# A change to a kernel

A Trainium2 kernel in raw Bass. Each change is traced through the code before it is run; then its result is given, and at the end why.

## The inputs

From the reference program:

~~~python
kernel_name = 'mk_prb_d1_jaxref_r4_49d362'
~~~

The reference program's inputs, by name, type and shape:

~~~text
L0_attn_x: float32 [4, 512, 512]
L0_attn_Win: float32 [2048, 512]
L0_attn_Wconv: float32 [1024, 1, 4]
L0_attn_bconv: float32 [1024]
L0_attn_Wx: float32 [160, 1024]
L0_attn_Wdt: float32 [1024, 128]
L0_attn_bdt: float32 [1024]
L0_attn_Wout: float32 [512, 1024]
L0_attn_A_log: float32 [1024, 16]
L0_attn_D: float32 [1024]
L0_ffn_w_gating: float32 [2, 512, 2048]
L0_ffn_w_linear: float32 [2048, 512]
~~~

## The kernel

This version passes the check below. Parts that the changes do not touch are left out, as marked.

~~~python
from contextlib import ExitStack
import concourse.bass as bass
from concourse import mybir
F32 = mybir.dt.float32
F32R = mybir.dt.float32r
BF16 = mybir.dt.bfloat16
FP8 = mybir.dt.float8e4
U8 = mybir.dt.uint8
ALU = mybir.AluOpType
ACT = mybir.ActivationFunctionType
P = 128
B, L, H = 4, 512, 512
DI, N, TAPS, R = 1024, 16, 4, 128
HID = 2048
T = B * L
HT = H // P
LT = L // P
KU = DI // P
EPS = 1e-5
FP8_MAX = 240.0
Z_CAP = 30.0
C_TAP, C_BCONV, C_BDT, C_D, NCOL = 0, 4, 5, 6, 7
CHUNK = 2048
CHUNKS = (2 * H // P * HID + HID // P * H) // CHUNK
CHUNKS_PER_B = CHUNKS // B
NS = 2
G = N // NS
G_AHEAD = G - 2
G_PER_B = G_AHEAD // (B - 1)
SLOTS = 4
WINS = 4
DTS = 4
EARLY = 5
PRODS = 8
M = N - 1
PROD0_ADDED = 8
BANKS = 2
HIDS = (3, 3, 3, 3, 4)
FFN_UNITS, MOST = len(HIDS), max(HIDS)
FFN, FFN_COPIED = (1, 4, 4, 4, 1), (6, 8, 8, 8, 6)
OUT_B, OUT_B_ADDED = (7, 0, 0, 0), (13, 6, 6, 6)
GATE = (11, 11, 11, 11, 11, 10, 11, 9)
OUT_A = {4: 8, 5: 0, 6: 0, 7: 0}
OUT_A_ADDED = {(4, 15): 0, (5, 5): 1, (6, 5): 2, (7, 5): 3}
LIN = {4: (), 5: ((0, 6),), 6: ((1, 4), (2, 8)), 7: ((3, 5),)}
LIN_MADE = {h: k for k in LIN for h, _ in LIN[k]}
LIN_COPIED = {(5, 13): 0, (6, 11): 1, (6, 15): 2, (7, 12): 3}
BACK = 3
def build(nc, x, xT, win_hs, win_gate, wdt, wx, cols, alog, wffn, wout, outT):
    dram = [nc.dram_tensor(name, shape, dt, kind="Internal").ap() for name, shape, dt in (
        ("xnT_d", [B, P, HT * L], F32), ("xn8_d", [B, P, HT * L], U8), ("unit_d", [B * KU, P, 3 * L], F32),
        ("bc_d", [B, 2 * N, L], F32), ("w8_d", [CHUNKS, P, CHUNK], U8))]
    with ExitStack() as both:
        ident = both.enter_context(nc.sbuf_tensor("ident", [P, P], F32))
        neg_a = both.enter_context(nc.sbuf_tensor("neg_a", [P, KU, N], F32))
        b_head = both.enter_context(nc.sbuf_tensor("b_head", [P, G_AHEAD * NS, L], F32))
        c_head = both.enter_context(nc.sbuf_tensor("c_head", [P, G_AHEAD * NS, L], F32))
        unit = both.enter_context(nc.sbuf_tensor("unit", [P, 2, 3, L], F32))
        b_head_loaded = both.enter_context(nc.semaphore("b_head_loaded"))
        c_loaded = [both.enter_context(nc.semaphore(f"c_loaded{g}")) for g in range(G)]
        unit_loaded = [both.enter_context(nc.semaphore(f"unit_loaded{i}")) for i in range(2)]
        ahead = b_head, c_head, unit, b_head_loaded, c_loaded, unit_loaded
        block_a(nc, x, win_hs, wx, wdt, cols, alog, wffn, ident, neg_a, ahead, dram)
        block_b(nc, xT, win_gate, wout, outT, ident, neg_a, ahead, dram)
def block_a(nc, x, win_hs, wx, wdt, cols, alog, wffn, ident, neg_a, ahead, dram):
    xnT_d, xn8_d, unit_d, bc_d, w8_d = dram
    b_head, c_head, unit, b_head_loaded, c_loaded, unit_loaded = ahead
    with ExitStack() as ctx:
        def sb(name, shape, dt=F32):
            return ctx.enter_context(nc.sbuf_tensor(name, shape, dt))
        def ps(name, shape):
            return ctx.enter_context(nc.psum_tensor(name, shape, F32))
        def sem(name):
            return ctx.enter_context(nc.semaphore(name))
        x_rest = c_head
        stats = sb("stats", [P, LT, 6])
        moments = sb("moments", [P, LT, 2])
        vare, sd, rstd, newton = (sb(n, [P, LT]) for n in ("vare", "sd", "rstd", "newton"))
        xnT = sb("xnT", [P, HT, L])
        xnT_hi = sb("xnT_hi", [P, HT, L], F32R)
        xnT_lo = sb("xnT_lo", [P, HT, L], F32R)
        xn8 = sb("xn8", [P, HT, L], U8)
        cols_sb = sb("cols_sb", [P, KU, NCOL])
        win_rest = sb("win_rest", [P, 2, HT * P])
        unit_rows = unit[:, :, :, :].rearrange("p i w l -> p (i w) l")
        xn = unit_rows[:, 0:LT, :]
        win_sb = [unit_rows[:, LT, :], unit_rows[:, LT + 1, :], win_rest[:, 0, :], win_rest[:, 1, :]]
        win_hi = sb("win_hi", [P, KU, HT * P], F32R)
        win_lo = sb("win_lo", [P, KU, HT * P], F32R)
        wx_hi = sb("wx_hi", [P, KU, R + 2 * N], F32R)
        wx_lo = sb("wx_lo", [P, KU, R + 2 * N], F32R)
        wdt_sb = sb("wdt_sb", [P, DI])
        conv = sb("conv", [P, 2, L])
        hs = sb("hs", [P, KU, L])
        hs_hi = sb("hs_hi", [P, 2, L], F32R)
        hs_lo = sb("hs_lo", [P, 2, L], F32R)
        hsd = sb("hsd", [P, 2, L])
        dtin = sb("dtin", [P, L])
        bc = sb("bc", [2 * N, L])
        soft = sb("soft", [P, 3, L])
        dt_du = sb("dt_du", [P, DTS, 2, L])
        wf = sb("wf", [P, CHUNK])
        wx_sb = wf[:, 0:KU * (R + 2 * N)].rearrange("p (k r) -> p k r", k=KU)
        w8 = sb("w8", [P, CHUNK], U8)
        tp = [ps(f"tp{i}", [P, L]) for i in range(2)]
        proj = [ps(f"proj{i}", [P, L]) for i in range(3)]
        dt_ps = ps("dt_ps", [P, L])
        bc_ps = ps("bc_ps", [P, L])
        z_bank = [ps("z_ps", [P, L]), dt_ps, bc_ps]
        ident_zero, ident_ready = sem("ident_zero"), sem("ident_ready")
        const_loaded, wdt_loaded = sem("const_loaded"), sem("wdt_loaded")
        alog_loaded, neg_a_ready = sem("alog_loaded"), sem("neg_a_ready")
        x_loaded, x_rest_loaded = sem("x_loaded"), sem("x_rest_loaded")
        var_ready, sd_ready = sem("var_ready"), sem("sd_ready")
        xn_ready, xn_used = sem("xn_ready"), sem("xn_used")
        tp_ready, xnT_ready, xnT_stored = sem("tp_ready"), sem("xnT_ready"), sem("xnT_stored")
        xn8_stored = sem("xn8_stored")
        wf_loaded, w8_ready, w8_stored = sem("wf_loaded"), sem("w8_ready"), sem("w8_stored")
        win_loaded, win_split = [sem(f"win_loaded{i}") for i in range(WINS)], sem("win_split")
        win_hi_ready, wx_hi_ready, wx_split = sem("win_hi_ready"), sem("wx_hi_ready"), sem("wx_split")
        lo_ready = sem("lo_ready")
        hs_hi_ready, hs_lo_ready, ssm_summed = sem("hs_hi_ready"), sem("hs_lo_ready"), sem("ssm_summed")
        proj_ready, tap_ready, conv_ready, hs_ready = sem("proj_ready"), sem("tap_ready"), sem("conv_ready"), sem("hs_ready")
        hsd_ready, hsd_stored = sem("hsd_ready"), [sem(f"hsd_stored{i}") for i in range(2)]
        ssm_copied, bc_stored = sem("ssm_copied"), sem("bc_stored")
        dt_mm, z_ready, exp_done, soft_ready = sem("dt_mm"), sem("z_ready"), sem("exp_done"), sem("soft_ready")
        dt_ready, du_ready = sem("dt_ready"), sem("du_ready")
        dt_du_stored = [sem(f"dt_du_stored{i}") for i in range(DTS)]
        dve_done = sem("dve_done")
        waited = sem("waited")
        block = ctx.enter_context(nc.Block())
        def row(tensor, n):
            return tensor[bass.ds(n, 1), :, :].rearrange("o p n -> p (o n)")
        def run_batches(eng, body):
            with eng.Fori(0, B - 1) as b:
                body(b, False)
            body(B - 1, True)
        @block.sync
        def _(sp):
            def wait(semaphore, value):
                sp.wait_ge(semaphore, value)
                sp.sem_inc(waited, 1)
            def load_x(b):
                tiles = x_rest[:, (b - 1) * LT:b * LT, :] if b else xn
                sp.dma_start(tiles, x[b * L:(b + 1) * L, :].rearrange("(t p) h -> p t h", p=P)
                             ).then_inc(x_rest_loaded if b else x_loaded, 16)
            def load_chunk(c):
                sp.dma_start(wf[:, :], row(wffn, c)).then_inc(wf_loaded, 16)
            load_x(0)
            for k in range(KU):
                if k == 2:
                    sp.dma_start(cols_sb[:, :, :], cols).then_inc(const_loaded, 16)
                    load_x(1)
                    sp.dma_start(wx_sb, wx).then_inc(const_loaded, 16)
                if k == WINS:
                    load_x(2)
                    load_x(3)
                    sp.dma_start(neg_a[:, :, :], alog).then_inc(alog_loaded, 16)
                if k >= WINS:
                    sp.wait_ge(win_split, k - WINS + 1)
                sp.dma_start(win_sb[k % WINS], win_hs[:, k, :]).then_inc(win_loaded[k % WINS], 16)
            sp.dma_start(wdt_sb[:, :], wdt).then_inc(wdt_loaded, 16)
            sp.wait_ge(wx_split, 1)
            load_chunk(0)
            def body(b, last):
                def chunk(i):
                    c = b * CHUNKS_PER_B + i
                    wait(w8_ready, c + 1)
                    sp.dma_start(row(w8_d, c), w8[:, :]).then_inc(w8_stored, 16)
                    if not (last and i == CHUNKS_PER_B - 1):
                        load_chunk(c + 1)
                if last:
                    for i in range(2):
                        wait(hsd_stored[i], 16 * (B - 1) * (KU // 2) + 16)
                        wait(dt_du_stored[i], 16 * (B - 1) * (KU // DTS) + 16)
                    wait(win_split, KU)
                    wait(xn_used, B)
                wait(xnT_ready, b * HT + HT + 2)
                sp.dma_start(row(xnT_d, b), xnT[:, :, :].rearrange("p k l -> p (k l)")).then_inc(xnT_stored, 16)
                sp.dma_start(row(xn8_d, b), xn8[:, :, :].rearrange("p k l -> p (k l)")).then_inc(xn8_stored, 16)
                for k in range(KU):
                    if k % 3 == 0:
                        chunk(k // 3)
                    wait(hsd_ready, b * KU + k + 2)
                    sp.dma_start(row(unit_d, b * KU + k)[:, 2 * L:3 * L], hsd[:, k % 2, :]).then_inc(hsd_stored[k % 2], 16)
                    if last and k < G_AHEAD:
                        sp.dma_start(c_head[:, k * NS:(k + 1) * NS, :].rearrange("p n l -> p (n l)"),
                                     bc_d[0:1, N + k * NS:N + (k + 1) * NS, :].rearrange("o n l -> o (n l)").broadcast_to([P, NS * L])
                                     ).then_inc(c_loaded[k], 16)
                    elif last:
                        u = k - G_AHEAD
                        sp.dma_start(unit[:, u, :, :].rearrange("p w l -> p (w l)"), row(unit_d, u)).then_inc(unit_loaded[u], 16)
                wait(ssm_copied, b + 1)
                sp.dma_start(row(bc_d, b), bc[:, :]).then_inc(bc_stored, 16)
                if not last:
                    wait(bc_stored, 32)
                    first, states = b * (G_PER_B * NS), G_PER_B * NS
                    sp.dma_start(b_head[:, bass.ds(first, states), :].rearrange("p n l -> p (n l)"),
                                 bc_d[0:1, bass.ds(first, states), :].rearrange("o n l -> o (n l)").broadcast_to([P, states * L])
                                 ).then_inc(b_head_loaded, 16)
                for k in range(KU):
                    wait(du_ready, b * KU + k + 1 + KU)
                    sp.dma_start(row(unit_d, b * KU + k)[:, 0:2 * L], dt_du[:, k % DTS, :, :].rearrange("p w l -> p (w l)")
                                 ).then_inc(dt_du_stored[k % DTS], 16)
            run_batches(sp, body)
            for stored in (xnT_stored, xn8_stored, bc_stored):
                wait(stored, 16 * B + 16)
            wait(w8_stored, 16 * CHUNKS + 16)
            for stored in hsd_stored:
                wait(stored, 16 * B * (KU // 2) + 16)
            for stored in dt_du_stored:
                wait(stored, 16 * B * (KU // DTS) + 16)
        @block.gpsimd
        def _(pool):
            nc.gpsimd.memset(ident[:, :], 0.0).then_inc(ident_zero, 1)
            pool.wait_ge(ident_zero, 1)
            nc.gpsimd.affine_select(out=ident[:, :], in_=ident[:, :], compare_op=ALU.not_equal, fill=1.0,
                                    base=0, pattern=[[-1, P]], channel_multiplier=1).then_inc(ident_ready, 1)
            for k in range(KU):
                pool.wait_ge(win_hi_ready, k + 1)
                nc.gpsimd.tensor_tensor(win_lo[:, k, :], win_sb[k % WINS], win_hi[:, k, :], ALU.subtract).then_inc(win_split, 1)
                if k == WINS:
                    pool.wait_ge(wx_hi_ready, 1)
                    nc.gpsimd.tensor_tensor(wx_lo[:, :, :], wx_sb, wx_hi[:, :, :], ALU.subtract).then_inc(wx_split, 1)
            def body(b, last):
                for k in range(KU):
                    pool.wait_ge(hs_hi_ready, b * KU + k + 1)
                    pool.wait_ge(ssm_summed, b * KU + k + 1)
                    nc.gpsimd.tensor_tensor(hs_lo[:, k % 2, :], hs[:, k, :], hs_hi[:, k % 2, :], ALU.subtract).then_inc(hs_lo_ready, 1)
                for k in range(KU):
                    pool.wait_ge(dt_ready, b * KU + k + 1 + KU)
                    nc.gpsimd.tensor_tensor(dt_du[:, k % DTS, 1, :], dt_du[:, k % DTS, 0, :], hs[:, k, :], ALU.mult).then_inc(du_ready, 1)
            run_batches(pool, body)
        @block.vector
        def _(dve):
            LN_LINKS, CONV_LINKS = 7, TAPS - 2
            links = [0]
            def link(ins):
                links[0] += 1
                ins.then_inc(dve_done, 1)
                dve.wait_ge(dve_done, links[0])
            def statistics(x_tile):
                for t in range(LT):
                    ins = nc.vector.bn_stats(out=stats[:, t, :], in_=x_tile(t))
                link(ins)
                dve.sem_inc(waited, 1)
                for t in range(LT):
                    ins = nc.vector.bn_aggr(out=moments[:, t, :], in_=stats[:, t, :])
                link(ins)
                nc.vector.tensor_scalar(vare[:, :], moments[:, :, 1], EPS, None, ALU.add).then_inc(var_ready, 1)
            def normalise(b, x_tile):
                dve.wait_ge(sd_ready, b + 1)
                link(nc.vector.reciprocal(rstd[:, :], sd[:, :]))
                link(nc.vector.tensor_tensor(newton[:, :], rstd[:, :], rstd[:, :], ALU.mult))
                link(nc.vector.tensor_tensor(newton[:, :], newton[:, :], vare[:, :], ALU.mult))
                link(nc.vector.tensor_scalar(newton[:, :], newton[:, :], -0.5, 1.5, ALU.mult, ALU.add))
                link(nc.vector.tensor_tensor(rstd[:, :], rstd[:, :], newton[:, :], ALU.mult))
                for t in range(LT):
                    ins = nc.vector.tensor_scalar(xn[:, t, :], x_tile(t), moments[:, t, 0:1], rstd[:, t:t + 1],
                                                  ALU.subtract, ALU.mult)
                ins.then_inc(xn_ready, 1)
            def low_tiles(b, first, last):
                for h in range(first, last):
                    dve.wait_ge(xnT_ready, b * HT + h + 1 + 2)
                    nc.vector.tensor_tensor(xnT_lo[:, h, :], xnT[:, h, :], xnT_hi[:, h, :], ALU.subtract).then_inc(lo_ready, 1)
# ... lines 266 to 275 left out
            def convolve(b, k):
                dve.wait_ge(tap_ready, b * KU + k + 1)
                for back in range(1, TAPS):
                    ins = nc.vector.scalar_tensor_tensor(
                        out=conv[:, k % 2, back:L], in0=proj[k % 3][:, 0:L - back],
                        scalar=cols_sb[:, k, C_TAP + TAPS - 1 - back:C_TAP + TAPS - back],
                        in1=conv[:, k % 2, back:L], op0=ALU.mult, op1=ALU.add)
                    if back < TAPS - 1:
                        link(ins)
                ins.then_inc(conv_ready, 1)
# ... lines 286 to 289 left out
            def body(b, last):
                def next_tile(t):
                    return x_rest[:, bass.ds(b * LT + t, 1), :].rearrange("p o h -> p (o h)")
                links[0] = b * (LN_LINKS + KU * CONV_LINKS) + LN_LINKS + CONV_LINKS
                for k in range(KU):
                    if k > 0:
                        convolve(b, k)
                    if k == 2 and not last:
                        statistics(next_tile)
                    if k == 3 and not last:
                        dve.wait_ge(xn_used, b + 1)
                        normalise(b + 1, next_tile)
                    if k in (1, 4, 7):
                        c = b * CHUNKS_PER_B + k // 3
                        dve.wait_ge(wf_loaded, c * 16 + 16)
                        dve.wait_ge(w8_stored, c * 16 + 16)
                        dve.sem_inc(waited, 1)
                        nc.vector.tensor_scalar(w8[:, :].bitcast(FP8), wf[:, :], FP8_MAX, -FP8_MAX,
                                                ALU.min, ALU.max, saturate=False).then_inc(w8_ready, 1)
                if not last:
                    low_tiles(b + 1, 0, HT - 1)
                def capped(k):
                    dve.wait_ge(dt_mm, b * KU + k + 1)
                    if k >= 3:
                        dve.wait_ge(dt_ready, b * KU + k - 2 + KU)
                    nc.vector.tensor_scalar(soft[:, k % 3, :], z_bank[k % 3][:, :], cols_sb[:, k, C_BDT:C_BDT + 1], Z_CAP,
                                            ALU.add, ALU.min).then_inc(z_ready, 1)
                capped(0)
                capped(1)
                if not last:
                    low_tiles(b + 1, HT - 1, HT)
                for k in range(KU):
                    dve.wait_ge(soft_ready, b * KU + k + 1)
                    dve.wait_ge(dt_du_stored[k % DTS], b * (16 * KU // DTS) + 16 * (k // DTS) + 16)
                    nc.vector.scalar_tensor_tensor(
                        out=dt_du[:, k % DTS, 0, :], in0=z_bank[k % 3][:, :], scalar=cols_sb[:, k, C_BDT:C_BDT + 1],
                        in1=soft[:, k % 3, :], op0=ALU.add, op1=ALU.max).then_inc(dt_ready, 1)
                    if k + 2 < KU:
                        capped(k + 2)
                    if k == KU - 2 and not last:
                        convolve(b + 1, 0)
            run_batches(dve, body)
        @block.scalar
        def _(act):
            def copy_tiles(b, first, last):
                for h in range(first, last):
                    act.wait_ge(tp_ready, b * HT + h + 1)
                    if h == 0:
                        act.wait_ge(xnT_stored, b * 16 + 16)
                        act.wait_ge(xn8_stored, b * 16 + 16)
                    nc.scalar.activation(xnT_hi[:, h, :], tp[h % 2][:, :], ACT.Copy)
                    nc.scalar.activation(xn8[:, h, :].bitcast(FP8), tp[h % 2][:, :], ACT.Copy, saturate=False)
                    nc.scalar.activation(xnT[:, h, :], tp[h % 2][:, :], ACT.Copy).then_inc(xnT_ready, 1)
            def deviation(b):
                act.wait_ge(var_ready, b + 1)
                nc.scalar.activation(sd[:, :], vare[:, :], ACT.Sqrt).then_inc(sd_ready, 1)
            act.sem_inc(xnT_ready, 2)
            act.sem_inc(ssm_summed, 2)
            act.sem_inc(du_ready, KU)
            act.sem_inc(hsd_ready, 1)
            deviation(0)
            copy_tiles(0, 0, HT)
            act.wait_ge(const_loaded, 32)
            nc.scalar.activation(wx_hi[:, :, :], wx_sb, ACT.Copy).then_inc(wx_hi_ready, 1)
            def newest_tap(b, k):
                act.wait_ge(proj_ready, b * KU + k + 1)
                if k >= 2:
                    act.wait_ge(hs_ready, b * KU + k - 1)
                nc.scalar.activation(conv[:, k % 2, :], proj[k % 3][:, :], ACT.Identity,
                                     bias=cols_sb[:, k, C_BCONV:C_BCONV + 1],
                                     scale=cols_sb[:, k, C_TAP + TAPS - 1:C_TAP + TAPS]).then_inc(tap_ready, 1)
            newest_tap(0, 0)
            act.wait_ge(alog_loaded, 16)
            nc.scalar.activation(neg_a[:, :, :], neg_a[:, :, :], ACT.Exp).then_inc(neg_a_ready, 1)
            def body(b, last):
                def silu(k):
                    act.wait_ge(conv_ready, b * KU + k + 1)
                    act.wait_ge(du_ready, b * KU + k + 1)
                    if k == 0:
                        act.wait_ge(hsd_ready, b * KU + 1)
                    nc.scalar.activation(hs[:, k, :], conv[:, k % 2, :], ACT.Silu).then_inc(hs_ready, 1)
                def high_part(k):
                    act.wait_ge(hs_ready, b * KU + k + 1)
                    act.wait_ge(ssm_summed, b * KU + k + 1)
                    nc.scalar.activation(hs_hi[:, k % 2, :], hs[:, k, :], ACT.Copy).then_inc(hs_hi_ready, 1)
                def skip_term(k):
                    act.wait_ge(hs_ready, b * KU + k + 1)
                    act.wait_ge(hsd_stored[k % 2], b * (16 * KU // 2) + 16 * (k // 2) + 16)
                    nc.scalar.activation(hsd[:, k % 2, :], hs[:, k, :], ACT.Copy,
                                         scale=cols_sb[:, k, C_D:C_D + 1]).then_inc(hsd_ready, 1)
                for k in range(1, KU):
                    newest_tap(b, k)
                    silu(k - 1)
                    high_part(k - 1)
                    if k >= 2:
                        skip_term(k - 2)
                    if k == 3 and not last:
                        deviation(b + 1)
                if not last:
                    copy_tiles(b + 1, 0, 1)
                silu(KU - 1)
                high_part(KU - 1)
                skip_term(KU - 2)
                if not last:
                    copy_tiles(b + 1, 1, HT - 1)
                act.wait_ge(ssm_summed, b * KU + KU + 2)
                act.wait_ge(bc_stored, b * 16 + 16)
                nc.scalar.activation(dtin[:, :], dt_ps[:, :], ACT.Copy)
                nc.scalar.activation(bc[:, :], bc_ps[0:2 * N, :], ACT.Copy).then_inc(ssm_copied, 1)
                nc.scalar.preload_act_table_set("natural_log_exp_and_others")
                if not last:
                    copy_tiles(b + 1, HT - 1, HT)
                skip_term(KU - 1)
                for k in range(KU):
                    act.wait_ge(z_ready, b * KU + k + 1)
                    nc.scalar.activation(soft[:, k % 3, :], soft[:, k % 3, :], ACT.Exp).then_inc(exp_done, 1)
                    act.wait_ge(exp_done, b * KU + k + 1)
                    nc.scalar.activation(soft[:, k % 3, :], soft[:, k % 3, :], ACT.Ln, bias=1.0).then_inc(soft_ready, 1)
                    if k == KU - 3 and not last:
                        newest_tap(b + 1, 0)
            run_batches(act, body)
        @block.tensor
        def _(pe):
            def transposes(b, first, last):
                for h in range(first, last):
                    if h == 0:
                        pe.wait_ge(xn_ready, b + 1)
                    pe.wait_ge(xnT_ready, b * HT + h + 1)
                    for t in range(LT):
                        ins = nc.tensor.transpose(tp[h % 2][:, t * P:(t + 1) * P], xn[:, t, h * P:(h + 1) * P], ident[:, :])
                    ins.then_inc(tp_ready, 1)
            def products(bank, hi, lo, high, low, start, stop):
                nc.tensor.matmul(bank, hi, low, start=start, stop=False)
                nc.tensor.matmul(bank, lo, high, start=False, stop=False)
                return nc.tensor.matmul(bank, hi, high, start=False, stop=stop)
            def project(b, k):
                if k >= 3:
                    pe.wait_ge(conv_ready, b * KU + k - 2)
                if k == 0:
                    pe.wait_ge(xnT_ready, b * HT + HT + 2)
                    pe.wait_ge(lo_ready, b * HT + HT)
                pe.wait_ge(win_split, k + 1)
                for h in range(HT):
                    part = slice(h * P, (h + 1) * P)
                    ins = products(proj[k % 3][:, :], win_hi[:, k, part], win_lo[:, k, part], xnT_hi[:, h, :], xnT_lo[:, h, :],
                                   h == 0, h == HT - 1)
                    if k == 0 and h == 0:
                        ins.then_inc(xn_used, 1)
                ins.then_inc(proj_ready, 1)
            for stored in [xnT_stored, xn8_stored, bc_stored, w8_stored] + hsd_stored + dt_du_stored:
                pe.sem_inc(stored, 16)
            pe.wait_ge(ident_ready, 1)
            transposes(0, 0, HT)
            project(0, 0)
            project(0, 1)
            pe.wait_ge(const_loaded, 32)
            pe.wait_ge(wx_split, 1)
            pe.wait_ge(wdt_loaded, 16)
            def body(b, last):
                def ssm_inputs(k):
                    pe.wait_ge(hs_lo_ready, b * KU + k + 1)
                    if k == 0:
                        pe.wait_ge(dt_ready, b * KU + KU)
                    high, low = hs_hi[:, k % 2, :], hs_lo[:, k % 2, :]
                    products(dt_ps[:, :], wx_hi[:, k, 0:R], wx_lo[:, k, 0:R], high, low, k == 0, k == KU - 1)
                    products(bc_ps[0:2 * N, :], wx_hi[:, k, R:], wx_lo[:, k, R:], high, low, k == 0, k == KU - 1
                             ).then_inc(ssm_summed, 1)
                def project_dt(k):
                    if k >= 3:
                        pe.wait_ge(dt_ready, b * KU + k - 2 + KU)
                    nc.tensor.matmul(z_bank[k % 3][:, :], wdt_sb[:, k * P:(k + 1) * P], dtin[:, :],
                                     start=True, stop=True).then_inc(dt_mm, 1)
                for k in range(2, KU):
                    project(b, k)
                    if k >= 3:
                        ssm_inputs(k - 3)
                if not last:
                    transposes(b + 1, 0, 2)
                ssm_inputs(KU - 3)
                ssm_inputs(KU - 2)
                if not last:
                    transposes(b + 1, 2, 3)
                ssm_inputs(KU - 1)
                if not last:
                    transposes(b + 1, 3, 4)
                pe.wait_ge(ssm_copied, b + 1)
                for k in range(KU):
                    project_dt(k)
                    if k in (2, 5) and not last:
                        project(b + 1, k // 3)
            run_batches(pe, body)
def pe_pieces(k):
    pieces = [[] for _ in range(1 + N)]
    def group(first, name, h=0):
        for c in range(4):
            pieces[first + c].append((name, h, c))
    if k < FFN_UNITS:
        for i in range(2 * HIDS[k]):
            pieces[FFN[k] + i].append(("ffn", i, 0))
    if k < HT:
        group(OUT_B[k], "out_b", k)
    else:
        group(OUT_A[k], "out_a", k - HT)
        for h, first in LIN[k]:
            group(first, "lin", h)
    group(GATE[k], "gate")
    return pieces
def bank_plan():
    order = []
    for k in range(KU):
        for pieces in pe_pieces(k):
            order += [(k, name, h) for name, h, c in pieces if c == 0]
    plan = {}
    for n, group in enumerate(order):
        twice = [(g, True, i) for i, g in enumerate(order)] + [(g, False, i) for i, g in enumerate(order[:n])]
        plan[group] = (n % BANKS, [(g, wrapped) for g, wrapped, i in reversed(twice) if i % BANKS == n % BANKS][:3])
    return plan
def block_b(nc, xT, win_gate, wout, outT, ident, neg_a, ahead, dram):
    xnT_d, xn8_d, unit_d, bc_d, w8_d = dram
    b_head, c_head, unit, b_head_loaded, c_loaded, unit_loaded = ahead
    plan = bank_plan()
    with ExitStack() as ctx:
        def sb(name, shape, dt=F32):
            return ctx.enter_context(nc.sbuf_tensor(name, shape, dt))
        def ps(name, shape):
            return ctx.enter_context(nc.psum_tensor(name, shape, F32))
        def sem(name):
            return ctx.enter_context(nc.semaphore(name))
        b_all = [b_head[:, g * NS:(g + 1) * NS, :] for g in range(G_AHEAD)]
        b_all += [sb(f"b_all{g}", [P, NS, L])[:, :, :] for g in range(G_AHEAD, G)]
        c_all = [c_head[:, g * NS:(g + 1) * NS, :] for g in range(G_AHEAD)]
        c_all += [sb(f"c_all{g}", [P, NS, L])[:, :, :] for g in range(G_AHEAD, G)]
        wgate = sb("wgate", [P, 2, HT * P])
        xnT = sb("xnT_b", [P, HT, L])
        xn8 = sb("xn8_b", [P, HT, L], U8)
        wout_sb = sb("wout_sb", [P, KU, H])
        wlin = sb("wlin", [P, HID // P, H], U8)
        wffn = sb("wffn", [P, 2, MOST, HT, 2, P], U8)
        y2 = sb("y2", [P, KU, L])
        sg = sb("sg", [P, L])
        dbu = sb("dbu", [P, SLOTS, L])
        early = sb("early", [P, EARLY, L])
        prod = sb("prod", [P, PRODS, L])
        prod0 = sb("prod0", [P, L])
        gate_bf = sb("gate_bf", [P, MOST, L], BF16)
        up_bf = sb("up_bf", [P, MOST, L], BF16)
        act8 = sb("act8", [P, HID // P, L], U8)
        ffn_bf = sb("ffn_bf", [P, HT, L], BF16)
        ident_bf = sb("ident_bf", [P, P], BF16)
        acc = sb("acc", [P, HT, L])
        y_t = sb("y_t", [P, L])
        da = [ps(f"da{i}", [P, L]) for i in range(SLOTS)]
        yT = [ps(f"yT{i}", [P, L]) for i in range(2)]
        mm = [ps(f"mm{i}", [P, L]) for i in range(BANKS)]
        last_banks = [mm[0], mm[1], da[0], da[1]]
        const_loaded = sem("const_loaded_b")
        b_loaded = [sem(f"b_loaded{g}") for g in range(G)]
        wgate_loaded = [sem(f"wgate_loaded{i}") for i in range(2)]
        wffn_loaded = [sem(f"wffn_loaded{i}") for i in range(2)]
        xnT_loaded, xn8_loaded = sem("xnT_loaded"), sem("xn8_loaded")
        acc_loaded = [sem(f"acc_loaded{h}") for h in range(HT)]
        out_stored = [sem(f"out_stored{h}") for h in range(HT)]
        da_ready, dbu_ready, scanned = sem("da_ready"), sem("dbu_ready"), sem("scanned")
        prod_ready, prod_used = sem("prod_ready"), sem("prod_used")
        prod0_ready, prod0_used = sem("prod0_ready"), sem("prod0_used")
        ident_bf_ready = sem("ident_bf_ready")
        y_t_ready, back_mm, y2_ready = sem("y_t_ready"), sem("back_mm"), sem("y2_ready")
        gate_mm, sg_ready = sem("gate_mm"), sem("sg_ready")
        ffn_mm, ffn_copied, gelu_ready = sem("ffn_mm"), sem("ffn_copied"), sem("gelu_ready")
        act_bf_ready, act8_ready = sem("act_bf_ready"), sem("act8_ready")
        lin_mm, lin_copied = sem("lin_mm"), sem("lin_copied")
        out_a_mm, out_a_added = sem("out_a_mm"), sem("out_a_added")
        out_b_mm, out_b_added = sem("out_b_mm"), sem("out_b_added")
        waited = sem("waited_b")
        block = ctx.enter_context(nc.Block())
        def ffn_groups(b, k):
            return b * (2 * HID // P) + 2 * sum(HIDS[:k])
        def wffn_loads(b, k):
            return b * (16 * sum(HIDS[k % 2::2])) + 16 * sum(HIDS[k % 2:k + 1:2])
        def bank_read(b, k, name, at):
            if name == "ffn":
                return ffn_copied, ffn_groups(b, k) + at + 1
            if name == "gate":
                return sg_ready, b * KU + k + 1
            if name == "out_b":
                return out_b_added, b * HT + k + 1
            return {"lin": lin_copied, "out_a": out_a_added}[name], b * HT + at + 1
        def unit_loads(b, k):
            return b * (16 * KU // 2) + 16 * (k // 2) + 16
        def run_units(eng, body):
            for k in range(HT):
                body(0, k, True)
            with eng.Fori(0, B - 1) as b:
                for k in range(HT, KU):
                    body(b, k, False)
                for k in range(HT):
                    body(b + 1, k, False)
            for k in range(HT, KU):
                body(B - 1, k, False)
        def row(tensor, n):
            return tensor[bass.ds(n, 1), :, :].rearrange("o p n -> p (o n)")
        @block.sync
        def _(sp):
            def wait(semaphore, value):
                sp.wait_ge(semaphore, value)
                sp.sem_inc(waited, 1)
            def load_unit(u, slot):
                sp.dma_start(unit[:, slot, :, :].rearrange("p w l -> p (w l)"), row(unit_d, u)).then_inc(unit_loaded[slot], 16)
            def load_wgate(k):
                sp.dma_start(wgate[:, k % 2, :], win_gate[k]).then_inc(wgate_loaded[k % 2], 16)
            def load_states(b, g, all_, first, loaded):
                src = bc_d[bass.ds(b, 1), first + g * NS:first + (g + 1) * NS, :].rearrange("o n l -> o (n l)")
                sp.dma_start(all_[g][:, :, :].rearrange("p n l -> p (n l)"),
                             src.broadcast_to([P, NS * L])).then_inc(loaded[g], 16)
            def load_wffn(k):
                for j in range(HIDS[k]):
                    tile = sum(HIDS[:k]) + j
                    sp.dma_start(wffn[:, k % 2, j, :, :, :].rearrange("p h s c -> p (h s c)"),
                                 w8_d[tile // 2, :, tile % 2 * (CHUNK // 2):(tile % 2 + 1) * (CHUNK // 2)]).then_inc(wffn_loaded[k % 2], 16)
            def load_xnT(b):
                sp.dma_start(xnT[:, :, :].rearrange("p k l -> p (k l)"), row(xnT_d, b)).then_inc(xnT_loaded, 16)
            def load_xn8(b):
                sp.dma_start(xn8[:, :, :].rearrange("p k l -> p (k l)"), row(xn8_d, b)).then_inc(xn8_loaded, 16)
            def load_acc(b, h):
                sp.dma_start(acc[:, h, :], xT[h * P:(h + 1) * P, bass.ds(b * L, L)]).then_inc(acc_loaded[h], 16)
            def store_out(b, h):
                wait(out_b_added, b * HT + h + 1 + HT)
                sp.dma_start(outT[h * P:(h + 1) * P, bass.ds(b * L, L)], acc[:, h, :]).then_inc(out_stored[h], 16)
            load_xn8(0)
            load_wffn(0)
            load_wgate(0)
            load_xnT(0)
            for g in range(G_AHEAD, G):
                load_states(0, g, b_all, 0, b_loaded)
                load_states(0, g, c_all, N, c_loaded)
            load_wgate(1)
            load_wffn(1)
            sp.dma_start(wlin[:, :, :].rearrange("p (c k) h -> p c (k h)", c=4),
                         w8_d[HID // P // 2:CHUNKS, :, :].rearrange("c p n -> p c n")).then_inc(const_loaded, 16)
            sp.dma_start(wout_sb[:, :, :], wout).then_inc(const_loaded, 16)
            for h in range(HT):
                load_acc(0, h)
            def loads(b, k, opening):
                u = b * KU + k
                last_batch = isinstance(b, int) and not opening
                if not (opening and k == 0) and not (last_batch and k == KU - 1):
                    wait(da_ready, u * N)
                    wait(dbu_ready, u * N)
                    wait(prod_used, u * M - M + PRODS)
                    load_unit(u + 1, (k + 1) % 2)
                    wait(gate_mm, u)
                    load_wgate((k + 1) % KU)
                if k < FFN_UNITS - 1 and not (opening and k == 0):
                    wait(ffn_mm, ffn_groups(b, k))
                    load_wffn(k + 1)
                if k == FFN_UNITS and not last_batch:
                    wait(ffn_mm, ffn_groups(b, k))
                    load_wffn(0)
                    load_xn8(b + 1)
                if k == KU - 1 and not last_batch:
                    for g in range(G):
                        wait(dbu_ready, u * N + (g + 1) * NS)
                        load_states(b + 1, g, b_all, 0, b_loaded)
                        wait(prod_ready, u * M + (g + 1) * NS - 1)
                        if g == 0:
                            wait(prod0_ready, u + 1)
                        load_states(b + 1, g, c_all, N, c_loaded)
                        if g == 4:
                            wait(gate_mm, u + 1)
                            load_xnT(b + 1)
            def outs(b, k):
                store_out(b - 1, k)
                wait(out_stored[k], b * 16)
                load_acc(b, k)
            for k in range(HT):
                loads(0, k, True)
            with sp.Fori(0, B - 1) as b:
                for k in range(HT, KU):
                    loads(b, k, False)
                for k in range(HT):
                    loads(b + 1, k, False)
                    outs(b + 1, k)
            for k in range(HT, KU):
                loads(B - 1, k, False)
            for h in range(HT):
                store_out(B - 1, h)
            for h in range(HT):
                wait(out_stored[h], 16 * B)
        @block.scalar
        def _(act):
            def sum_of(u, k):
                act.wait_ge(prod_used, u * M + M + PRODS - 1)
                nc.scalar.activation(y_t[:, :], yT[k % 2][:, :], ACT.Copy).then_inc(y_t_ready, 1)
            def body(b, k, opening):
                u = b * KU + k
                before = (k - 1) % KU
                first = opening and k == 0
                for n in range(N):
                    if n == EARLY and not first:
                        act.wait_ge(gate_mm, u)
                        if not (opening and k == 1):
# ... lines 691 to 700 left out
                    if n >= EARLY:
                        act.wait_ge(prod_ready, u * M + n - SLOTS)
                    elif not first:
                        act.wait_ge(scanned, u * N - N + n + 1)
                    nc.scalar.activation(da[n % SLOTS][:, :] if n >= EARLY else early[:, n, :], unit[:, k % 2, 0, :], ACT.Exp,
                                         scale=neg_a[:, k, n:n + 1]).then_inc(da_ready, 1)
                    if k < FFN_UNITS and 0 <= n - FFN_COPIED[k] < 2 * HIDS[k]:
                        at = n - FFN_COPIED[k]
                        if at == 0 and not first:
                            act.wait_ge(act8_ready, b * FFN_UNITS + k)
                        act.wait_ge(ffn_mm, ffn_groups(b, k) + at + 1)
# ... lines 712 to 750 left out
        def _(dve):
            def times_c(b, k, n):
                u = b * KU + k
                dve.wait_ge(scanned, u * N + n + 1)
                dve.wait_ge(prod_used, u * M + n)
                if k == 0 and (n == 1 or n % NS == 0):
                    dve.wait_ge(c_loaded[n // NS], b * 16 + 16)
                nc.vector.tensor_tensor(prod[:, n % PRODS, :], da[n % SLOTS][:, :], c_all[n // NS][:, n % NS, :], ALU.mult).then_inc(prod_ready, 1)
            def gated(u, k):
                dve.wait_ge(back_mm, u + 1)
                dve.wait_ge(sg_ready, u + 1)
                nc.vector.tensor_tensor(y2[:, k, :], yT[k % 2][:, :], sg[:, :], ALU.mult).then_inc(y2_ready, 1)
            def add_first_half(b, h):
                dve.wait_ge(acc_loaded[h], b * 16 + 16)
                dve.wait_ge(out_a_mm, b * HT + h + 1)
                nc.vector.tensor_tensor(acc[:, h, :], mm[plan[(HT + h, "out_a", h)][0]][:, :], acc[:, h, :],
                                        ALU.add).then_inc(out_a_added, 1)
            def add_second_half(b, h, bank):
                dve.wait_ge(out_b_mm, b * HT + h + 1)
                dve.wait_ge(out_a_added, b * HT + h + 1)
                nc.vector.tensor_tensor(acc[:, h, :], bank[:, :], acc[:, h, :], ALU.add).then_inc(out_b_added, 1)
            def body(b, k, opening):
                u = b * KU + k
                first = opening and k == 0
                for n in range(N):
                    dve.wait_ge(da_ready, u * N + n + 1)
                    dve.wait_ge(dbu_ready, u * N + n + 1)
                    if n == 0 and not first:
                        dve.wait_ge(prod0_used, u)
                    if 0 < n < SLOTS and not first:
                        dve.wait_ge(prod_ready, u * M + n - SLOTS + 1)
                    state = prod0 if n == 0 else da[n % SLOTS]
# ... lines 783 to 788 left out
                    elif n == 0 and not opening:
                        times_c(b - 1, KU - 1, N - 1)
                    if k < HT and n == OUT_B_ADDED[k] and not opening:
                        add_second_half(b - 1, k, mm[plan[(k, "out_b", k)][0]])
                    if n == 4 and 1 <= k <= FFN_UNITS:
# ... lines 794 to 796 left out
                    if n == 5 and 1 <= k <= FFN_UNITS:
                        dve.wait_ge(act_bf_ready, b * FFN_UNITS + k)
                        dve.sem_inc(waited, 1)
                        nc.vector.tensor_scalar(act8[:, sum(HIDS[:k - 1]):sum(HIDS[:k]), :].bitcast(FP8), gate_bf[:, 0:HIDS[k - 1], :],
                                                FP8_MAX, -FP8_MAX, ALU.min, ALU.max, saturate=False).then_inc(act8_ready, 1)
                    if n == 6 and not first:
                        gated(u - 1, (k - 1) % KU)
                    if (k, n) in OUT_A_ADDED:
# ... lines 805 to 811 left out
        def _(pe):
            def back(u, k):
                pe.wait_ge(y_t_ready, u + 1)
                for t in range(LT):
                    ins = nc.tensor.transpose(yT[k % 2][:, t * P:(t + 1) * P], y_t[:, t * P:(t + 1) * P], ident[:, :])
                ins.then_inc(back_mm, 1)
            def project_out(bank, h, c, first):
                return nc.tensor.matmul(bank[:, :], wout_sb[:, c, h * P:(h + 1) * P], y2[:, c, :],
                                        start=(c == first), stop=(c == KU // 2 - 1))
            def add_ffn(bank, b, h):
                pe.wait_ge(lin_copied, b * HT + h + 1)
                return nc.tensor.matmul(bank[:, :], ident_bf[:, :], ffn_bf[:, h, :], start=False, stop=True)
            def take_bank(b, k, group, opening):
                bank, befores = plan[(k,) + group]
                for i, ((kb, name, at), wrapped) in enumerate(befores):
                    if not (opening and (wrapped or name == "out_b")) and not (i and name == "out_b"):
                        pe.wait_ge(*bank_read(b - 1 if wrapped else b, kb, name, at))
                    if name != "out_b" and not (opening and wrapped):
                        break
                return mm[bank]
# ... lines 832 to 884 left out
            def add_state(k, product, last):
                for t in range(LT):
                    ins = nc.tensor.matmul(yT[k % 2][:, t * P:(t + 1) * P], product[:, t * P:(t + 1) * P], ident[:, :],
                                           start=False, stop=last, is_transpose=True, skip_group_check=True)
                return ins
            def body(b, k, opening):
                u = b * KU + k
                first = opening and k == 0
                before, *after = pe_pieces(k)
                for piece in before:
# ... lines 895 to 898 left out
                for t in range(LT):
                    nc.tensor.matmul(yT[k % 2][:, t * P:(t + 1) * P], unit[:, k % 2, 2, t * P:(t + 1) * P], ident[:, :],
                                     start=(t == 0), stop=False, is_transpose=True, skip_group_check=True)
                for n, pieces in enumerate(after):
                    if n > 0:
                        pe.wait_ge(prod_ready, u * M + n)
                        add_state(k, prod[:, n % PRODS, :], n == N - 1).then_inc(prod_used, 1)
                    if n == PROD0_ADDED:
                        pe.wait_ge(prod0_ready, u + 1)
                        add_state(k, prod0, False).then_inc(prod0_used, 1)
                    if n == BACK and not first:
                        back(u - 1, (k - 1) % KU)
                    for piece in pieces:
                        beside(b, k, piece, opening)
            pe.sem_inc(prod_used, PRODS - 1)
# ... lines 914 to 916 left out
            def begin(h):
                for c in range(KU // 2, KU - 1):
                    project_out(last_banks[h], h, c, KU // 2)
# ... lines 920 to 933 left out
def kernel(L0_attn_x, L0_attn_Win, L0_attn_Wconv, L0_attn_bconv, L0_attn_Wx, L0_attn_Wdt, L0_attn_bdt,
# ... lines 935 to 959 left out
    args = [nc.dram_tensor(name, a.shape, mybir.dt.from_np(a.dtype), kind="ExternalInput").ap() for name, a in arrays.items()]
    outT = nc.dram_tensor("out", (H, T), F32, kind="ExternalOutput").ap()
# ... lines 962 to 965 left out
~~~

## The check

Each version is built for the chip and then run in the instruction-level simulator with its race detector on. The run must end, and the outputs must be finite and agree with the reference within bounds. A version can fail by a data race, a semaphore race, a deadlock, NaN or inf, wrong values, a read of memory that it has not written, or a refusal by the build. The simulator fills memory that was never written with NaN and refuses most reads of bytes that still belong to an earlier tile.

## Change 1, to the kernel above

~~~diff
--- before.py
+++ after.py
@@ -37,10 +37,10 @@
 BANKS = 2
 HIDS = (3, 3, 3, 3, 4)
 FFN_UNITS, MOST = len(HIDS), max(HIDS)
-FFN, FFN_COPIED = (1, 4, 4, 4, 1), (6, 8, 8, 8, 6)
+FFN, FFN_COPIED = (3, 4, 4, 4, 3), (8, 8, 8, 8, 8)
 OUT_B, OUT_B_ADDED = (7, 0, 0, 0), (13, 6, 6, 6)
 GATE = (11, 11, 11, 11, 11, 10, 11, 9)
-OUT_A = {4: 8, 5: 0, 6: 0, 7: 0}
+OUT_A = {4: 8, 5: -3, 6: -3, 7: -3}
 OUT_A_ADDED = {(4, 15): 0, (5, 5): 1, (6, 5): 2, (7, 5): 3}
 LIN = {4: (), 5: ((0, 6),), 6: ((1, 4), (2, 8)), 7: ((3, 5),)}
 LIN_MADE = {h: k for k in LIN for h, _ in LIN[k]}
@@ -482,7 +482,7 @@
     pieces = [[] for _ in range(1 + N)]
     def group(first, name, h=0):
         for c in range(4):
-            pieces[first + c].append((name, h, c))
+            pieces[max(first + c, 0)].append((name, h, c))
     if k < FFN_UNITS:
         for i in range(2 * HIDS[k]):
             pieces[FFN[k] + i].append(("ffn", i, 0))
~~~

### Trace

1. The diff in order.
 - `FFN` for k = 0 and 4 moves from piece 1 to piece 3. `FFN_COPIED` for k = 0 moves from 6 to 8, and for k = 4 also from 6 to 8. Touched: PE banks `mm0`/`mm1`, `ffn_mm`, `ffn_copied`.
 - `OUT_A` for k = 5, 6, 7 moves from 0 to -3. Touched: banks, `out_a_mm`, `y2`.
 - `pieces[max(first + c, 0)]` clamps the index in `group`. `bank_plan` is recomputed from all of these.

2. Index ranges. `pieces` has 17 entries. For k = 4, 2*HIDS = 8, so ffn sits at 3..10. Its copies run at ACT n = 8..15, and the last n is 15, so all eight happen. For k = 0, ffn sits at 3..8 and its copies at n = 8..13. No copy is dropped.

3. The clamp. For k = 5, first + c = -3, -2, -1, 0, all of which go to pieces[0]. The order c = 0, 1, 2, 3 is kept, so `start=(c == first)` still comes first and `stop` last. The group stays the first one of its unit and has one c == 0 entry. Its operands are y2 of units 0..3, and `gated` made unit 3 at n = 6 of unit 4. The DVE add at (5, 5) still comes later. For k = 6 and 7 the group is likewise first. This hunk closes.

4. Unit k = 0: does out_b now collide with ffn? Pieces: ffn0..4 at 3..7, out_b c0 at 7 (appended after ffn4), ffn5 at 8, out_b c1..c3 at 8..10, gate at 11. Group order: ffn0, 1, 2, 3, 4, out_b, ffn5, gate. With `n % BANKS`, out_b shares with ffn3 and gate; ffn5 shares with ffn4. Nothing enters out_b's bank between pieces 7 and 10.

5. Does gate at k = 0 stall for ever? Piece 11 is PE n = 10. `take_bank` waits for `out_b_added`, which the DVE gives at n = 13. out_b ended at piece 10, already issued. ACT n = 13 needs `prod_ready` of u*M + 9. A `times_c` of n = 12 needs `prod_used` of u*M + 12; the initial 7 plus the ten products PE has added in this unit exceed that. ffn5 at PE n = 7 waits for the copy of ffn4 at ACT n = 12, which needs `prod_ready` u*M + 8; that is reachable too. In the opening, out_b is skipped and the loop goes on to ffn3. No cycle is visible here; the part of `beside` that emits the pieces is left out.

6. Unit k = 4. ffn i is at 3 + i; `OUT_A[4]` = 8 gives out_a at 8, 9, 10, 11; gate starts at 11. Entries with c == 0:
 - 3..8: ffn0..ffn5, then out_a (piece 8, appended after ffn5)
 - 9: ffn6
 - 10: ffn7
 - 11: gate
 Group order: ffn0..5, out_a, ffn6, ffn7, gate. Before the change it was ffn0..7, out_a, gate.

7. Banks. Calling ffn0's bank p: ffn4 p, ffn5 q, out_a p, ffn6 q, ffn7 p, gate q. ffn7 takes out_a's bank at piece 10, while out_a still has c = 3 at piece 11. Pieces 10 and 11 are PE n = 9 and n = 10.

8. What does `take_bank` emit for ffn7? `befores[0]` is (4, "out_a", 0), not wrapped. The condition holds, since name is not "out_b" and opening is False for k = 4. `bank_read` returns `out_a_added, b * HT + 1`, so for b = 0 PE waits for `out_a_added` >= 1 and then breaks.

9. Who gives that increment? Only `add_first_half(0, 0)` at (4, 15), after `dve.wait_ge(out_a_mm, b * HT + h + 1)` = 1. `beside`, which increments `out_a_mm`, is left out; the group ends with the matmul `stop=(c == KU // 2 - 1)`, c = 3, which is piece 11. PE issues that only after its piece 10 wait. So PE n = 9 waits for the DVE, and the DVE at n = 15 waits for PE n = 10. The preceding PE pieces c = 0..2 do not complete the sum. The Trainium skill gives matmuls program order, and only LDWEIGHTS may be pulled ahead, so the later piece cannot pass the wait.

10. Could the DVE fail earlier, or something race first? The wait precedes ffn7's write, so bank p is not overwritten. Units 0..3 run as in steps 4 and 5; k = 1..3 have ffn at 4..9 and out_b at 0..3, unchanged. ffn6 at piece 9 takes q, whose previous holder ffn5 is copied at ACT n = 13; that needs `prod_ready` u*M + 9, reachable with PE at n = 8.

11. Weighing: the clamp and unit 0 close. Unit 4 of the first batch holds a cycle between PE and DVE on every schedule, since `out_a` and `ffn7` overlap in one bank. The forecast is a hang; the only doubt is the unseen place of the `out_a_mm` increment.

Verdict before the run: it deadlocks (chance of passing: 3 in 100).

### Result

The version deadlocked.

~~~text
DeadlockException: Deadlock detected!
simulate(): machine quiescent with 9 timeline(s) still parked — deadlock:
  Core 0: PE waits for DVE, DVE waits for PE.
  The program has branches, so an instruction said to be still to come may never run.
  Core 0: PE is stuck at I-7585 (EventSemaphore, just before kernel.py:846): out_a_added (Sem207) is 0 and must be >= 1. DVE I-5162 (TensorTensor, kernel.py:766) would add 1, but DVE is stuck at it; 7 more instructions would add to it.
  Core 0: DVE is stuck at I-5162 (TensorTensor, kernel.py:766): out_a_mm (Sem206) is 0 and must be >= 1. PE I-7598 (Matmult, kernel.py:819) would add 1, but comes 11 instructions after I-7585, where PE is stuck; 7 more instructions would add to it.
  Core 0: SP is stuck at I-1991 (EventSemaphore, just before kernel.py:599): gate_mm (Sem197) is 4 and must be >= 5. PE I-7627 (Matmult, kernel.py:858) would add 1, but comes 32 instructions after I-7585, where PE is stuck; 11 more instructions would add to it.
  Core 0: PL is stuck at I-3926 (TensorTensor, kernel.py:742): scanned (Sem188) is 80 and must be >= 81. DVE I-4972 (TensorScalarPtr, kernel.py:783) adds 1 on each pass of its loop, and DVE is stuck in that loop at I-5162; 191 more instructions would add to it.
  Core 0: ACT is stuck at I-2782 (Acti
~~~

## Trying a fix

Step 9 found this fault: PE at I-7585 needs `out_a_added` (0, wanted 1), while DVE I-5162 needs `out_a_mm` (0, wanted 1), whose PE increment comes 11 instructions later. The repair must start `out_a` in unit 4 only after `ffn7` has taken its bank.

~~~diff
--- before.py
+++ after.py
@@ -41,5 +41,5 @@
 OUT_B, OUT_B_ADDED = (7, 0, 0, 0), (13, 6, 6, 6)
 GATE = (11, 11, 11, 11, 11, 10, 11, 9)
-OUT_A = {4: 8, 5: -3, 6: -3, 7: -3}
+OUT_A = {4: 10, 5: -3, 6: -3, 7: -3}
 OUT_A_ADDED = {(4, 15): 0, (5, 5): 1, (6, 5): 2, (7, 5): 3}
 LIN = {4: (), 5: ((0, 6),), 6: ((1, 4), (2, 8)), 7: ((3, 5),)}
~~~

At piece 10 `ffn7` is appended before `out_a`, so `out_a` takes ffn6's bank and gate takes ffn7's. Those copies, at ACT n = 14 and 15, need only products 10 and 11. The sum ends at piece 13, PE n = 12, before the DVE's n = 15 needs it. The risk is the unseen gelu: if it precedes ACT n = 15 in unit 4, the moved copies come too late. It likely stands in the next unit. Chance of passing: 83 in 100.

The patched version passed the check.

The run confirms that unit 4 ends with every value that change 1 moved kept; the version was not run on a chip. The patch cures the fault and gives up the start of out_a at piece 8. "The repair must start `out_a` in unit 4 only after `ffn7`" is too strong: ffn7 at piece 9 would fall in the other bank. The place of gelu was guessed at left-out lines.

## Why change 1 failed

`bank_plan` deals the two banks in the order of the c == 0 pieces, and `take_bank` waits for the reader of the bank's earlier group. A group may therefore not take a bank whose holder still has a matmul to come on PE. Before the change `FFN[4]` = 1 put ffn7 in piece 8, ahead of out_a, so all eight ffn groups came before it.

A chip would hang too (not run): the waits are in the program, and the hang-debugging page of the Trainium skill lists unsatisfiable semaphore waits as a cause.

The trace in hindsight. The trace's forecast of a deadlock was right, and steps 6 to 9 decided it. Step 9 has one false detail: it counts c = 2 of out_a among the matmuls that precede the wait. `pe_pieces` appends ffn7 to piece 10 before `group` appends c = 2, so only c = 0 and c = 1 come before it. The cycle does not depend on this.

Step 9 rested on the left-out `beside` for the place of the `out_a_mm` increment, and the message settles that it comes after the wait. Step 5 also left `beside` open. The patched version keeps the new places of unit 0 and the clamped `OUT_A` entries and passed over all batches, which agrees with steps 3 and 5.

To carry over. When a piece schedule moves and banks are dealt by start order, list the groups whose spans overlap and check that none takes the bank of one whose last piece is still to come on the same engine.
